# A change to a kernel

A Trainium2 kernel in raw Bass. Each change is traced through the code before it is run; then its result is given, and at the end why.

## The inputs

From the reference program:

~~~python
kernel_name = 'mk_sandwich_d1_jaxref_r4_856e08'
~~~

The reference program's inputs, by name, type and shape:

~~~text
L0_attn_hidden_states: float32 [4, 1024, 512]
L0_attn_W_in: float32 [512, 2048]
L0_attn_b_in: float32 [2048]
L0_attn_conv_w: float32 [4, 1024]
L0_attn_conv_b: float32 [1024]
L0_attn_W_x: float32 [1024, 160]
L0_attn_W_dt: float32 [128, 1024]
L0_attn_b_dt: float32 [1024]
L0_attn_W_out: float32 [1024, 512]
L0_attn_b_out: float32 [512]
L0_attn_a_log: float32 [1024, 16]
L0_attn_d_param: float32 [1024]
L0_ffn_SU_ug: float32 [512]
L0_ffn_SU_dp: float32 [2048]
L0_ffn_Wscale_ug: float32 [4096]
L0_ffn_Wscale_dp: float32 [512]
L0_ffn_W_up: float32 [2048, 512]
L0_ffn_W_gate: float32 [2048, 512]
L0_ffn_W_down: float32 [512, 2048]
~~~

## The kernel

This version passes the check below. Parts that the changes do not touch are left out, as marked.

~~~python
import concourse.bass as bass
from concourse import mybir
from contextlib import ExitStack
F32 = mybir.dt.float32
F32R = mybir.dt.float32r
ALU = mybir.AluOpType
ACT = mybir.ActivationFunctionType
P = 128
DM, DI, NST, DTR, KC = 512, 1024, 16, 128, 4
FF = 2048
BATCH, SEQ = 4, 1024
TOK = BATCH * SEQ
# ... lines 13 to 18 left out
KT = DM // P
DT = DI // P
HALO = KC - 1
def wait_first(eng, sem, value, passed):
    eng.wait_ge(sem, value)
    eng.sem_inc(passed, 1)
HT = FF // P
def fused_block(nc, x, W, scratch_bc, scratch_ug, scratch_wd, out):
# ... lines 27 to 47 left out
    with ExitStack() as once:
        once.enter_context(nc.sbuf_tensor("tail_pad0", [P, 8 * KT * T + 7 * T + 3 * TB * DM + TB * DI + DT * DM], F32))
        for place, i in enumerate((4, 5, None, 1, 2, 0, 3)):
# ... lines 51 to 56 left out
    with ctx:
# ... lines 58 to 61 left out
        def sem(name):
            return ctx.enter_context(nc.semaphore(name))
        wug = [sb(f"wug{i}", [P, 4, KT, P], F32R) for i in range(2)]
        wd = [sb(f"wd{i}", [P, 2, DM], F32R) for i in range(2)]
        fxT = [sb(f"fxT_{s}", [P, KT, T], F32R) for s in ("hi", "lo")]
# ... lines 67 to 84 left out
        RING = 4
# ... lines 86 to 117 left out
        da0 = sb("da0", [P, NST, DT])
        NQ, DQ = 4, DT // 4
        hT = pb("hT", [P, DI])
        da = [pb(f"decay{i}", [P, DQ, T]) for i in range(2)]
        pM = pb("pM", [P, 2, T])
        pF = pb("pF", [P, 2, T])
        pD = [pb(f"pD{i}", [P, DM]) for i in range(TB)]
        loaded = sem("loaded"); loaded_late = sem("loaded_late"); setup_d = sem("setup_d"); setup_p = sem("setup_p"); setup_a = sem("setup_a")
        x_in = sem("x_in"); res_in = [sem("res_in0"), sem("res_in1")]; out_stored = [sem("out_stored0"), sem("out_stored1")]
        w_piece = [sem(f"w_piece{i}") for i in range(RING)]
        ug_kept, wd_kept = ([sem(f"{name}_kept{i}") for i in range(len(KEPT))] for name in ("ug", "wd"))
        ug_in = [sem("ug_in0"), sem("ug_in1")]; wd_in = [sem("wd_in0"), sem("wd_in1")]
        stats_done, mv_done, veps_done, rstd_done, mrs_done, shift_done = (
            {w: sem(f"{name}_{w}_done") for w in NORMS} for name in ("stats", "mv", "veps", "rstd", "mrs", "shift"))
        xn_done = sem("xn_done"); fn_done = sem("fn_done"); on_done = sem("on_done"); zn_done = sem("zn_done")
        z_evac = sem("z_evac"); x2_done = sem("x2_done"); z_added = sem("z_added"); last_down = sem("last_down"); last_step = sem("last_step"); last_rstd = sem("last_rstd"); last_done = sem("last_done")
        da_zeroed = sem("da_zeroed"); halo_done = sem("halo_done")
        m_filled = sem("m_filled"); m_evac = sem("m_evac")
        tap_done = sem("tap_done"); tap_added = sem("tap_added"); conv_done = sem("conv_done"); gate_done = sem("gate_done")
        bc_stored = sem("bc_stored")
        bb_in = [sem("bb_in0"), sem("bb_in1")]
        delta_done = sem("delta_done"); u_done = sem("u_done")
        da_done = sem("da_done"); da0_raw = sem("da0_raw"); da0_done = sem("da0_done"); inject_done = sem("inject_done")
        prod_done = sem("prod_done"); dbx_done = sem("dbx_done"); half_done = sem("half_done"); scan_done = sem("scan_done")
        carry_done = sem("carry_done"); h_turned = sem("h_turned"); acc_done = sem("acc_done")
        x_turned = sem("x_turned"); xT_evac = sem("xT_evac"); fx_turned = sem("fx_turned"); fx_hi = sem("fx_hi"); fx_lo = sem("fx_lo")
        y_turned = sem("y_turned"); y_skip = sem("y_skip"); y_gated = sem("y_gated"); out_mm = sem("out_mm")
        ug_mm = sem("ug_mm"); tanh_done = sem("tanh_done"); silu_done = sem("silu_done"); p_done = sem("p_done")
        p_hi = sem("p_hi"); p_lo = sem("p_lo"); down_mm = sem("down_mm")
        NLOAD, NLATE = 11, 3
# ... lines 148 to 154 stand in the diff
        LAST = NCH + 2
        SPARE = (NCH - 2) * HT
        def chunk(c):
            return c if 0 <= c < NCH else None
        M_AFTER_FRONT = [("hid", i) for i in range(4)]
        M_DELTA = [("rows", 0), ("turn", 0)] + [("dt", i) for i in range(4)]
        M_FIRST = [("hid", 0), ("hid", 1), ("conv", 0), ("hid", 2), ("conv", 1), ("hid", 3), ("conv", 2), ("conv", 3)]
        M_SEQ = [(kind, 0, i) for kind, i in M_FIRST + M_DELTA]
        T_SEQ = [("x", 0, 0)]
        PIECES = [("hid", 0, dt) for dt in range(DT - len(w_first))]
        for c in range(LAST + 1):
            cur, front, back, ff = chunk(c), chunk(c + 1), chunk(c - 1), chunk(c - 2)
            if front is not None:
                M_SEQ += [("hid", front, i) for i in range(4)]
                T_SEQ += [("x", front, 0)]
                PIECES += [("hid", front, dt) for dt in range(DT)]
            if back is not None:
                M_SEQ += [("out", back, i) for i in range(TB)]
                T_SEQ += [("h", back, TB * (NST - 1))]
            if ff is not None:
                T_SEQ += [("f", ff, 0)]
            if back is not None:
                T_SEQ += [("h", back, TB * NST - 1), ("y", back, 0)]
            if cur is not None:
                M_SEQ += [("gate", cur, i) for i in range(2)]
                PIECES += [("gate", cur, dt) for dt in range(DT)]
                T_SEQ += [("h", cur, 0)]
            if back is not None:
                T_SEQ += [("y", back, 1)]
            if front is not None:
# ... lines 185 to 188 left out
        M_NO = {use: i for i, use in enumerate(M_SEQ)}
        T_NO = {use: i for i, use in enumerate(T_SEQ)}
        PIECE_NO = {use: i for i, use in enumerate(PIECES)}
# ... lines 192 to 197 left out
        def kept(no):
            j, ft = divmod(no, HT)
# ... lines 200 to 206 left out
        RING_NO = {no: i for i, no in enumerate(RINGED)}
# ... lines 208 to 214 left out
            return c % CPB == 0
        def save_no(c, n):
            return NST * sum(saves(i) for i in range(c)) + n + 1
        def decay_no(c):
            return sum(not restarts(i) for i in range(c + 1))
        def inject_no(c, part):
            return 2 * sum(not restarts(i) for i in range(c)) + part + 1
        def prod_no(c, i):
            return (NST + 1) * sum(not restarts(j) for j in range(c)) + i + 1
        PE_HID = {0: (0, range(0, 5)), 1: (0, range(5, 8)), 2: (1, range(0, 3)), 3: (1, range(3, 8)),
                  4: (2, range(0, 2)), 5: (2, range(2, 8)), 6: (3, range(0, 2)), 7: (3, range(2, 8))}
        PE_OUT = {8: range(0, 1), 9: range(1, 4), 10: range(4, 5), 11: range(5, 8), 12: range(8, 9), 13: range(9, 12),
                  14: range(12, 13), 15: range(13, 16)}
        PE_GATE = {16: (0, range(0, 2)), 17: (0, range(2, 8)), 18: (1, range(0, 2)), 19: (1, range(2, 8)),
                   28: (2, range(0, 2)), 29: (2, range(2, 8)), 30: (3, range(0, 2)), 31: (3, range(2, 8))}
        PE_XPROJ = {20: range(0, 4), 21: range(4, 12), 22: range(12, 16)}
        PE_DT = {24: 0, 25: 1, 26: 2, 27: 3}
        UG_SLOT = {2 + 2 * ft: ft for ft in range(HT - 1)}
        DOWN_SLOT = {7 + 2 * ft: ft for ft in range(HT - 3)}
        DOWN_LATE = {3: HT - 2, 5: HT - 1}
        ACT_HID = {2: 0, 4: 1, 6: 2, 8: 3}
        ACT_TAPS = {8: 0, 9: 1, 10: 2, 12: 3, 13: 4, 14: 5, 15: 6, 16: 7}
        DVE_OUT = {12: 0, 16: 1}
        ACT_GATE = {18: 0, 20: 1, 30: 2}
        ACT_DT = {25: 0, 26: 1, 27: 2, 28: 3}
        POOL_ADDS = {5: (0,), 6: (1, 2), 7: (3, 4), 8: (5, 6), 9: (7,)}
        GROUPS = ([("up", 0), ("down", 0), ("up", 1)] + [("down", q) for q in range(1, KT)] + [("up", q) for q in range(2, KT)]
                  + [("gate", q) for q in range(KT)])
        LAST_DOWN = max(g for g, (name, q) in enumerate(GROUPS) if name == "down")
        NTILE = KT * len(GROUPS)
# ... lines 245 to 250 stand in the diff
        def in_use(g):
            return [IN_BUF[i] for i in UG_GROUPS if i < g].count(IN_BUF[g])
        def next_in(g):
            return [i for i in UG_GROUPS if i > g and IN_BUF[i] == IN_BUF[g]][:1]
        def split_row(s, o):
            g, r = divmod(o, KT)
            t = split[f"{SETS[g]}_{s}"]
            return t[:, r, :].rearrange("p (a m) -> p a m", a=KT) if GROUPS[g][0] == "down" else t[:, :, :].rearrange("p a (k m) -> p k a m", k=KT)[:, r, :, :]
        def bank_tiles(o):
            return had_bank[o % len(had_bank)].rearrange("p (a m) -> p a m", a=KT)
        def had_scale(o):
            g, r = divmod(o, KT)
            return row_scale[:, KT * GROUPS[g][1] + r:KT * GROUPS[g][1] + r + 1] if GROUPS[g][0] == "down" else su_ug[:, r:r + 1]
        HAD_PE, HAD_EVAC, HAD_STORE, HAD_LOAD = ({(c, k): [] for c in range(2) for k in range(SLOTS)} for i in range(4))
        steps_of = lambda o: 2 if GROUPS[o // KT][0] == "down" else KT
        HAD_EVAC[0, 0] += [3]
        HAD_STORE[0, 1] += [0]
        HAD_LOAD[0, 0] += UG_GROUPS[1:2]
        todo = [(o, i) for o in range(KT, NTILE) for i in range(steps_of(o))]
        for c in range(2):
            for k in range(SLOTS):
                room = (4 if k == 0 or 8 <= k < 16 else 3 if 23 <= k < 28 else 2) if c == 0 else 2
                while room and todo:
                    o, i = todo.pop(0)
                    HAD_PE[c, k].append((o, i))
                    room -= 1
                    if i == steps_of(o) - 1:
                        at = divmod(SLOTS * c + k + 1, SLOTS)
                        HAD_EVAC[at].append(o)
                        if o % KT == KT - 1:
                            HAD_STORE[divmod(SLOTS * c + k + (1 if SETS[o // KT] == "r" else 2), SLOTS)].append(o // KT)
                            HAD_LOAD[at] += UG_GROUPS[3:5] if o // KT == LAST_DOWN else next_in(o // KT) if o // KT in UG_GROUPS else []
        DVE_COLS = 400
        TURNED = 14
        def scale_down(eng, i, cols, done):
# ... lines 286 to 288 left out
            eng.tensor_tensor(pong[:, tiles, cols], pong[:, tiles, cols],
                              wscale[:, :, cols].broadcast_to([P, TILES // 2, cols.stop - cols.start]), ALU.mult).then_inc(done, 1)
        def butterfly(eng, i, stride, cols, done, count):
# ... lines 292 to 295 left out
            eng.wait_ge(done, count)
            eng.tensor_tensor(d0, s0, s1, ALU.add).then_inc(done, 1)
            eng.tensor_tensor(d1, s0, s1, ALU.subtract).then_inc(done, 1)
        block = ctx.enter_context(nc.Block())
        def run(front0, slot):
            front0()
            for c in range(LAST + 1):
                for k in range(SLOTS):
# ... lines 304 to 307 left out
        def _(sp):
            def load_pieces(kind, j, pair):
                no = PIECE_NO[kind, j, 2 * pair]
                if no >= RING:
                    old = PIECES[no - RING]
                    wait_first(sp, m_filled, M_NO[old[0], old[1], old[2] // 2] + 1, sp_passed)
# ... lines 314 to 316 left out
            def load_x(j):
                if j:
                    wait_first(sp, x_turned, j, sp_passed)
                sp.dma_start(xb[:, :, :], rows_of(x, j)).then_inc(x_in, 16)
            def free_kept(i):
                wait_first(sp, y_gated, NCH - 1, sp_passed)
                if i in (1, 2, 3):
                    wait_first(sp, scan_done, NQ * NST * NCH, sp_passed)
                if i in (4, 5):
                    wait_first(sp, h_turned, TB * NST * NCH, sp_passed)
            def load_ug(j, ft):
                no = j * HT + ft
                if kept(no) is not None:
                    if second_use(no):
                        wait_first(sp, ug_mm, FIRST_USE + 1, sp_passed)
# ... lines 332 to 338 left out
                if i >= 2:
                    wait_first(sp, ug_mm, RINGED[i - 2] + 1, sp_passed)
                if no == 0:
                    for part in ("r_hi", "r_lo"):
                        wait_first(sp, had_stored[part], 16 * SETS.count("r"), sp_passed)
                sp.dma_start(wug[i % 2][:, :, :, :].bitcast(F32), scratch_ug[ft, :, :, :].rearrange("p s (k m) -> p s k m", k=KT)).then_inc(ug_in[i % 2], 16)
            def load_wd(j, ft):
                no = j * HT + ft
                if kept(no) is not None:
                    if second_use(no):
                        wait_first(sp, down_mm, FIRST_USE + 1, sp_passed)
# ... lines 350 to 355 left out
                if i >= 2:
                    wait_first(sp, down_mm, RINGED[i - 2] + 1, sp_passed)
                if no == 0:
                    wait_first(sp, had_mm, NTILE, sp_passed)
                sp.dma_start(wd[i % 2][:, :, :].bitcast(F32), scratch_wd[ft, :, :, :]).then_inc(wd_in[i % 2], 16)
            def store_bc(j):
                wait_first(sp, m_evac, M_NO["turn", j, 0] + 1, sp_passed)
                for tb in range(TB):
                    sp.dma_start(scratch_bc[j:j + 1, :, tb * P:(tb + 1) * P].rearrange("a n t -> (a n) t"),
                                 bc[2 * NST * tb:2 * NST * (tb + 1), :]).then_inc(bc_stored, 16)
            def b_rows(j, g):
                if g < 2:
                    wait_first(sp, bc_stored, 16 * TB * (j + 1), sp_passed)
                if NG * j + g >= 2:
                    wait_first(sp, dbx_done, j * NST + NBG * (g - 1), sp_passed)
                sp.dma_start(bb[g % 2][:, :, :],
                             scratch_bc[j:j + 1, NBG * g:NBG * (g + 1), :].broadcast_to([P, NBG, T])).then_inc(bb_in[g % 2], 16)
            def load_res(j):
                if j >= 2:
                    wait_first(sp, out_stored[j % 2], 16 * (j // 2), sp_passed)
                if j == 0:
                    wait_first(sp, had_stored["y_lo"], 16 * SETS.count("y"), sp_passed)
                sp.dma_start(xr[j % 2][:, :, :], rows_of(x, j)).then_inc(res_in[j % 2], 16)
            def store_last():
                for tb in range(TB):
                    wait_first(sp, last_done, tb + 1, sp_passed)
                    sp.dma_start(out[NCH - 1, tb * P:(tb + 1) * P, :], xr[(NCH - 1) % 2][:, tb, :]).then_inc(out_stored[(NCH - 1) % 2], 16)
            def store_out(j):
                if j == NCH - 1:
                    store_last()
                    return
                wait_first(sp, z_added, j + 1, sp_passed)
                sp.dma_start(rows_of(out, j), xr[j % 2][:, :, :]).then_inc(out_stored[j % 2], 16)
            def load_had(g):
                name, q = GROUPS[g]
                older = [i for i in UG_GROUPS if i < g and IN_BUF[i] == IN_BUF[g]]
                if older or IN_BUF[g]:
                    wait_first(sp, had_mm, KT * ((older[-1] if older else LAST_DOWN) + 1), sp_passed)
                sp.dma_start(had_in[IN_BUF[g]][:, :, :], W[f"W_{name}"].rearrange("(k p) f -> p k f", p=P)[:, :, DM * q:DM * (q + 1)]
# ... lines 395 to 402 stand in the diff
                    else:
                        dst = scratch_ug[KT * q:KT * (q + 1), :, 2 * (name == "gate") + s, :]
                    sp.dma_start(dst.rearrange("a p m -> p a m"), split[place][:, :, :].bitcast(F32)).then_inc(had_stored[place], 16)
            def load_down(i):
                tiles = slice(TILES // 2 * i, TILES // 2 * (i + 1))
                sp.dma_start(pong[:, tiles, :], W["W_down"].rearrange("(k p) m -> p k m", p=P)[:, tiles, :]).then_inc(down_in[i], 16)
            def load_out():
                for part in ("x_hi", "x_lo"):
                    wait_first(sp, had_stored[part], 16 * SETS.count("x"), sp_passed)
                sp.dma_start(w_out[:, :, :], W["W_out"].rearrange("(k p) n -> p k n", p=P)).then_inc(w_out_in, 16)
            def front0():
                load_x(0)
                for dst, src in ((ident[:, :], W["ident"]), (taps[:, :, :], W["conv_w"]), (b_in[:, :], W["b_in"]),
                                 (b_conv[:, :], W["conv_b"]), (b_dt[:, :], W["b_dt"]), (d_skip[:, :], W["d_param"]),
                                 (a_neg[:, :, :], W["a_log"]), (half_gate[:, :], W["Wscale_ug"]),
                                 (h128[0][:, :], W["h128"]), (su_ug[:, :], W["SU_ug"]), (su_dp[:, :], W["SU_dp"])):
                    sp.dma_start(dst, src).then_inc(loaded, 16)
                load_pieces("hid", 0, 0)
                load_pieces("hid", 0, 1)
                sp.dma_start(wscale[:, :, :], W["Wscale_dp"].rearrange("(a b n) -> a b n", a=1, b=1).broadcast_to([P, 1, DM])).then_inc(wscale_in, 16)
                load_down(0)
                for i in range(len(w_first)):
                    sp.dma_start(w_first[i][:, :, :], W["W_in"][DT - len(w_first) + i, :, :, :]).then_inc(w_first_in, 16)
                for dst, src in ((w_x[:, :, :], W["W_x"].rearrange("(k p) n -> p k n", p=P)), (w_dt[:, :], W["W_dt"]),
                                 (b_out[:, :], W["b_out"].rearrange("(a n) -> a n", a=1).broadcast_to([P, DM]))):
                    sp.dma_start(dst, src).then_inc(loaded_late, 16)
                load_x(1)
                load_down(1)
                load_had(0)
                load_pieces("hid", 1, 0)
# ... lines 433 to 435 left out
            def slot(c, k, cur, front, back, ff, fold):
# ... lines 437 to 457 left out
                for g in HAD_STORE.get((c, k), ()):
                    store_had(g)
                for g in HAD_LOAD.get((c, k), ()):
# ... lines 461 to 481 left out
        def _(pe):
# ... lines 483 to 538 left out
            def in_proj(kind, j, pair, steps):
                for i in steps:
                    a, kt = divmod(i, KT)
# ... lines 542 to 567 left out
            def x_proj(j, steps):
                for i in steps:
                    tb, dt = divmod(i, DT)
# ... lines 571 to 582 left out
                mm.then_inc(m_filled, 1)
            def dt_proj(j, pair):
                if dt_bank(j, pair) is pM:
                    begin_m(("dt", j, pair) if j or pair < 3 else ("dt", 0, 1))
                for a in range(2):
                    dt = 2 * pair + a
                    mm = pe.matmul(dt_bank(j, pair)[:, a, :], w_dt[:, dt * P:(dt + 1) * P], dtin[:, :], start=True, stop=True)
                mm.then_inc(m_filled, 1)
            def out_proj(j, steps):
                for i in steps:
                    tb, dt = divmod(i, DT)
                    if dt == 0:
                        begin_m(("out", j, tb))
                    if i == 0:
                        pe.wait_ge(y_gated, j + 1)
                        if j == 0:
                            pe.wait_ge(w_out_in, 16)
                    o = pM[:, :, :].rearrange("p a t -> p (a t)")
                    mm = pe.matmul(o, gate[:, dt, tb * P:(tb + 1) * P], w_out[:, dt, :], start=(dt == 0), stop=(dt == DT - 1))
                    if dt == DT - 1:
                        mm.then_inc(m_filled, 1)
            PASSES = ((0, 0), (0, 1), (1, 0))
            def up_gate(j, ft):
                no = j * HT + ft
                if kept(no) is None:
                    pe.wait_ge(ug_in[RING_NO[no] % 2], 16 * (RING_NO[no] // 2 + 1))
                else:
                    pe.wait_ge(ug_kept[kept(no)], 32 if second_use(no) else 16)
                if ft == 0:
                    pe.wait_ge(fx_lo, 2 * (j + 1))
# ... lines 613 to 619 stand in the diff
                    for kt in range(KT):
                        for i, (a, b) in enumerate(PASSES):
                            mm = pe.matmul(gate_up_bank(no)[:, which, :], ug_tile(no)[:, 2 * which + a, kt, :], fxT[b][:, kt, :],
                                           start=(kt == 0 and i == 0), stop=(kt == KT - 1 and i == len(PASSES) - 1))
                mm.then_inc(ug_mm, 1)
            def down(j, ft):
                no = j * HT + ft
                if kept(no) is None:
                    pe.wait_ge(wd_in[RING_NO[no] % 2], 16 * (RING_NO[no] // 2 + 1))
                else:
                    pe.wait_ge(wd_kept[kept(no)], 32 if second_use(no) else 16)
                pe.wait_ge(p_lo, no + 1)
                if ft == 0 and j:
                    pe.wait_ge(z_evac, TB * j)
                split = (prod_hi[no % 2], prod_lo[no % 2])
                for tb in range(TB):
                    for i, (a, b) in enumerate(PASSES):
                        mm = pe.matmul(pD[tb][:, :], split[a][:, tb * P:(tb + 1) * P], wd_tile(no)[:, b, :],
                                       start=(ft == 0 and i == 0), stop=(ft == HT - 1 and i == len(PASSES) - 1))
                    if no == NCH * HT - 1:
                        mm.then_inc(last_down, 1)
                if no < NCH * HT - 1:
                    mm.then_inc(down_mm, 1)
            def had(o, i):
                g, r = divmod(o, KT)
                if i == 0:
                    if o == 0:
                        pe.wait_ge(had_setup, 5)
                    if o == KT:
# ... lines 649 to 655 stand in the diff
                    src, last, minus = had_in[IN_BUF[g]][:, i, :], i == KT - 1, (r & i).bit_count() % 2
                else:
                    tile = KT * GROUPS[g][1] + r
                    src, last, minus = w_down[:, tile % (TILES // 2) + TILES // 2 * i, :], i == 1, tile // (TILES // 2) * i
                mm = pe.matmul(had_bank[o % len(had_bank)], h128[minus][:, :], src, start=(i == 0), stop=last)
                if last:
                    mm.then_inc(had_mm, 1)
            def slot(c, k, cur, front, back, ff, fold):
                in_slot(c, k, cur, front, back, ff, fold)
                if c != 1 or k < 4:
                    hadamard(c, k)
            def hadamard(c, k):
                for o, i in HAD_PE.get((c, k), ()):
                    had(o, i)
            def in_slot(c, k, cur, front, back, ff, fold):
                n, tb = divmod(k, 2)
                if cur is None and fold is not None and k < 4:
                    tail_slot(k, back, ff, fold)
                    return
                if k == 0:
                    if front is not None:
                        turn_x(front)
                    if fold is not None:
                        down(fold, HT - 3)
                    if back is not None:
                        turn_h(back, NST - 1, 0)
                    if fold is not None:
                        up_gate(fold, HT - 1)
                    return
                if k == 1:
# ... lines 686 to 716 left out
                if back is not None:
                    out_proj(back, PE_OUT.get(k, ()))
                if cur is not None and k in PE_GATE:
                    in_proj("gate", cur, *PE_GATE[k])
                if front is not None:
                    x_proj(front, PE_XPROJ.get(k, ()))
# ... lines 723 to 760 left out
                    else:
                        conv_first(pair)
                for i in range(KT):
                    had(0, i)
                pe.wait_ge(loaded_late, 16 * NLATE)
                x_proj(0, range(TB * DT))
                turn_rows(0)
                for pair in range(4):
                    dt_proj(0, pair)
                for o in range(1, KT):
                    for i in range(KT):
                        had(o, i)
            run(front0, slot)
        @block.scalar
        def _(act):
            def full(use):
                act.wait_ge(m_filled, M_NO[use] + 1)
            def normalise(w, dst, src, j, done):
                act.wait_ge(shift_done[w], j + 1)
                for tb in range(TB):
                    act.activation(dst[:, tb, :], src[:, tb, :], ACT.Identity, scale=rstd[w][:, tb:tb + 1],
                                   bias=shift[w][:, tb:tb + 1]).then_inc(done, 1)
            def xT(j):
                act.wait_ge(x_turned, j + 1)
                if j >= 2:
                    act.wait_ge(m_filled, M_NO["gate", j - 2, 3] + 1)
                act.activation(xnT[j % 2][:, :, :].rearrange("p k t -> p (k t)"), hT[:, :], ACT.Copy).then_inc(xT_evac, 1)
            def had_high(o):
                g, r = divmod(o, KT)
                act.wait_ge(had_mm, o + 1)
                if o == 0:
# ... lines 792 to 798 stand in the diff
                    act.wait_ge(had_mm, NTILE)
                if j:
                    act.wait_ge(ug_mm, HT * j)
                for i in range(2):
                    act.activation(fxT[0][:, 2 * i:2 * i + 2, :].rearrange("p k t -> p (k t)"), hT[:, i * DM:(i + 1) * DM],
                                   ACT.Copy).then_inc(fx_hi, 1)
            def hidden(j, pair):
                if pair == 0:
                    act.wait_ge(halo_done, j + 1)
                full(("hid", j, pair))
                for a in range(2):
                    dt = 2 * pair + a
                    e = act.activation(hid[:, dt, HALO:], pM[:, a, :], ACT.Identity, bias=b_in[:, dt:dt + 1])
                e.then_inc(m_evac, 1)
            def make_diag(pair):
                for dt in (2 * pair, 2 * pair + 1):
                    for k in range(KC):
                        e = act.activation(diag[:, dt, k, :], ident[:, :], ACT.Copy, scale=taps[:, dt, k:k + 1])
                e.then_inc(diag_done, 1)
            def conv_first(pair):
                full(("conv", 0, pair))
                for a in range(2):
                    dt = 2 * pair + a
                    e = act.activation(conv[0][:, dt, :], da[pair % 2][:, a, :], ACT.Identity, bias=b_conv[:, dt:dt + 1])
                e.then_inc(m_evac, 1)
            def conv_taps(j, dt):
                if dt == 0 and j >= 2:
                    act.wait_ge(y_gated, j - 1)
                act.wait_ge(m_evac, M_NO["hid", j, dt // 2] + 1)
                if DT * (j - 1) + dt >= 2:
                    act.wait_ge(tap_added, HALO * (DT * (j - 1) + dt - 1))
                act.activation(conv[j % 2][:, dt, :], hid[:, dt, HALO:], ACT.Identity, scale=taps[:, dt, HALO:HALO + 1],
                               bias=b_conv[:, dt:dt + 1])
                for k in range(HALO):
                    e = act.activation(tap[dt % 2][:, k, :], hid[:, dt, k:k + T], ACT.Copy, scale=taps[:, dt, k:k + 1])
# ... lines 834 to 840 left out
            def x_proj(j):
                full(("rows", j, 0))
                act.activation(dt_rows[:, :, :], pM[:, :, 0:DTR], ACT.Copy)
                act.activation(bcT[j % 2][:, :, :], pM[:, :, DTR:DTR + 2 * NST], ACT.Copy).then_inc(m_evac, 1)
            def turn_rows(j):
# ... lines 846 to 848 left out
                act.activation(bc[:, :], pM[0:TB * 2 * NST, 1, 0:P], ACT.Copy)
                act.activation(dtin[:, :], pM[:, 0, :], ACT.Copy).then_inc(m_evac, 1)
# ... lines 851 to 864 left out
            def exps(c, n, quarters):
                for q in quarters:
# ... lines 867 to 875 left out
                    for i in range(DQ):
                        dt = DQ * q + i
                        e = act.activation(da[q % 2][:, i, 1:], delta[c % 2][:, dt, 1:], ACT.Exp, scale=a_neg[:, dt, n:n + 1])
# ... lines 879 to 893 left out
            def tanh(j, ft):
# ... lines 895 to 898 left out
                act.activation(th[:, :], gate_up_bank(no)[:, 1, :], ACT.Tanh, scale=half_gate[:, HT + ft:HT + ft + 1]).then_inc(tanh_done, 1)
            def high(j, ft):
# ... lines 901 to 904 left out
                act.activation(prod_hi[no % 2][:, :], prod[no % 2][:, :], ACT.Copy).then_inc(p_hi, 1)
            def down_evac(j):
# ... lines 907 to 909 left out
                for tb in range(TB):
                    act.activation(fo[:, tb, :], pD[tb][:, :], ACT.Copy).then_inc(z_evac, 1)
            def slot(c, k, cur, front, back, ff, fold):
                n, s = divmod(k, 2)
                if cur is not None:
                    exps(cur, n, (2 * s, 2 * s + 1))
                for o in HAD_EVAC.get((c, k), ()):
# ... lines 917 to 994 left out
        def _(dve):
# ... lines 996 to 1015 left out
            def last_rows(tb):
# ... lines 1017 to 1021 left out
                dve.tensor_scalar(rows, rows, mrs["z"][:, tb:tb + 1], None, ALU.subtract).then_inc(last_done, 1)
# ... lines 1023 to 1034 left out
            def scan(c, n, q):
# ... lines 1036 to 1045 left out
                if q == 0 and NST * c + n >= 2:
                    dve.wait_ge(h_turned, TB * (NST * c + n - 1))
                    old, m = divmod(NST * c + n - 2, NST)
                    if saves(old):
                        dve.wait_ge(carry_done, save_no(old, m))
# ... lines 1051 to 1055 left out
            def add_h(c, n, tb):
                i = NST * TB * c + TB * n + tb
                cn = bcT[c % 2][:, tb, NST + n:NST + n + 1]
                dve.wait_ge(h_turned, i + 1)
                if c == 1 and n == 0 and tb == 0:
                    dve.wait_ge(had_stored["y_hi"], 16 * SETS.count("y"))
                if n == 0:
                    dve.tensor_scalar(acc[c % 2][:, tb, :], hT[:, :], cn, None, ALU.mult).then_inc(acc_done, 1)
                else:
                    dve.wait_ge(acc_done, i - TB + 1)
                    dve.scalar_tensor_tensor(acc[c % 2][:, tb, :], hT[:, :], cn, acc[c % 2][:, tb, :],
                                             ALU.mult, ALU.add).then_inc(acc_done, 1)
            def skip(j, i):
                dve.wait_ge(y_turned, DT // 4 * j + i + 1)
                for a in range(DT // 2):
                    dt = DT // 2 * i + a
                    dve.scalar_tensor_tensor(conv[j % 2][:, dt, :], conv[j % 2][:, dt, :], d_skip[:, dt:dt + 1],
                                             hT[:, a * T:(a + 1) * T], ALU.mult, ALU.add).then_inc(y_skip, 1)
            def f_low(j):
                for i in range(2):
                    dve.wait_ge(fx_hi, 2 * j + i + 1)
                    part = lambda t: t[:, 2 * i:2 * i + 2, :].rearrange("p k t -> p (k t)")
                    dve.tensor_tensor(part(fxT[1]), hT[:, i * DM:(i + 1) * DM], part(fxT[0]).bitcast(F32),
                                      ALU.subtract).then_inc(fx_lo, 1)
            def silu_up(j, ft):
                no = j * HT + ft
                dve.wait_ge(tanh_done, no + 1)
                if no >= 2:
                    dve.wait_ge(p_lo, no - 1)
                dve.scalar_tensor_tensor(prod[no % 2][:, :], th[:, :], 1.0, gate_up_bank(no)[:, 1, :], ALU.add, ALU.mult).then_inc(silu_done, 1)
                dve.wait_ge(silu_done, no + 1)
                dve.tensor_tensor(prod[no % 2][:, :], gate_up_bank(no)[:, 0, :], prod[no % 2][:, :], ALU.mult).then_inc(p_done, 1)
# ... lines 1088 to 1101 stand in the diff
                    x_stats(c + 2)
                if k == 29 and back is not None:
                    f_stats(back)
                if cur is not None:
                    scan(cur, n, 2 * tb)
                if k == 1:
                    if ff is not None:
                        f_low(ff)
                if k in (2, 3) and back is not None:
                    skip(back, k - 2)
                if k == 7 and fold is not None:
                    if fold < NCH - 1:
                        z_stats(fold)
                    else:
                        for tb in range(TB):
                            last_stats(tb)
                        for tb in range(TB):
                            last_rows(tb)
                if k == 13 and back is not None:
                    o_stats(back, 0)
                if k == 17 and back is not None:
                    o_stats(back, 1)
                if cur is not None:
                    scan(cur, n, 2 * tb + 1)
                if k == 1 and cur is None and fold is not None:
                    silu_up(fold, HT - 1)
                if n and cur is not None:
                    add_h(cur, n - 1, tb)
                elif n == 0 and back is not None:
                    add_h(back, NST - 1, tb)
                if back is not None and k in DVE_OUT:
# ... lines 1133 to 1137 left out
            def front0():
# ... lines 1139 to 1160 left out
                had_low(0)
# ... lines 1162 to 1165 left out
                for o in (1, 2):
                    had_low(o)
            run(front0, slot)
        @block.gpsimd
        def _(pool):
# ... lines 1171 to 1207 left out
            def inject(c, part):
                which = (slice(0, NST - 2), slice(NST - 2, NST))[part]
                pool.wait_ge(carry_done, save_no(c - 1, which.stop - 1))
                if part == 0:
                    pool.wait_ge(da0_done, decay_no(c))
                pool.tensor_tensor(da0[:, which, :], da0[:, which, :], carry[:, which, :], ALU.mult).then_inc(inject_done, 1)
            def product(c, n, tiles, done, count):
                g = n // NBG
                rows = bb[g % 2][:, n % NBG:n % NBG + 1, :].broadcast_to([P, tiles.stop - tiles.start, T])
                pool.tensor_tensor(dbx[n % 2][:, tiles, :], u[:, tiles, :], rows,
                                   ALU.mult).then_inc(done if restarts(c) else prod_done, 1)
# ... lines 1219 to 1222 left out
                pool.tensor_tensor(dbx[n % 2][:, tiles, 0], dbx[n % 2][:, tiles, 0], da0[:, n, tiles], ALU.add).then_inc(done, 1)
# ... lines 1224 to 1247 left out
                    return
                pool.wait_ge(delta_done, c)
                pool.wait_ge(dbx_done, NST * c)
                if decay_no(c) == 1:
                    pool.wait_ge(setup_d, 2)
                pool.tensor_tensor(da0[:, :, :], a_neg[:, :, :].rearrange("p d n -> p n d"),
                                   delta[c % 2][:, :, 0:1].rearrange("p d a -> p a d").broadcast_to([P, NST, DT]),
                                   ALU.mult).then_inc(da0_raw, 1)
            def gating(j):
                pool.wait_ge(y_skip, DT * (j + 1))
                pool.wait_ge(gate_done, j + 1)
                pool.tensor_tensor(gate[:, :, :], conv[j % 2][:, :, :], gate[:, :, :], ALU.mult).then_inc(y_gated, 1)
            def add_taps(j, dt):
                pool.wait_ge(tap_done, DT * (j - 1) + dt + 1)
                for k in range(HALO):
                    no = HALO * (DT * (j - 1) + dt) + k
                    if k:
                        pool.wait_ge(tap_added, no)
                    pool.tensor_tensor(conv[j % 2][:, dt, :], conv[j % 2][:, dt, :], tap[dt % 2][:, k, :], ALU.add).then_inc(tap_added, 1)
            def low(j, ft):
                no = j * HT + ft
                pool.wait_ge(p_hi, no + 1)
                if no >= 2:
                    pool.wait_ge(down_mm, no - 1)
                pool.tensor_tensor(prod_lo[no % 2][:, :], prod[no % 2][:, :], prod_hi[no % 2][:, :].bitcast(F32),
                                   ALU.subtract).then_inc(p_lo, 1)
            def add_out(j):
                pool.wait_ge(on_done, TB * (j + 1))
                pool.wait_ge(res_in[j % 2], 16 * (j // 2 + 1))
                pool.tensor_tensor(xr[j % 2][:, :, :], xr[j % 2][:, :, :], ob[:, :, :], ALU.add).then_inc(x2_done, 1)
# ... lines 1278 to 1283 stand in the diff
                n = k // 2
                if cur is not None:
                    if n == 0:
                        first_product(cur, 1)
                    else:
                        b_times_u(cur, n)
                if fold is not None and n in (1, 2):
                    low(fold, HT - 3 + n)
                if n == 2 and cur is not None and not restarts(cur):
                    inject(cur, 1)
                if ff is not None and n >= 3:
                    low(ff, n - 3)
                if n == 3 and back is not None:
                    gating(back)
                if n == 5 and fold is not None:
                    if fold < NCH - 1:
                        moments("z", fold)
                    else:
                        for tb in range(TB):
                            last_moments(tb)
                if front is not None:
                    for dt in POOL_ADDS.get(n, ()):
                        add_taps(front, dt)
                if n == 9:
                    if front is not None and chunk(c + 2) is not None:
                        halo(c + 2)
                    if fold is not None and fold < NCH - 1:
                        add_z(fold)
                if back is not None:
                    if n == 10:
                        moments("o", back)
                    if n == 12:
                        add_out(back)
                    if n == 15:
# ... lines 1318 to 1323 stand in the diff
                        first_product(front, 0)
                    if ff is not None:
                        low(ff, HT - 3)
            def front0():
                pool.memset(hid[:, :, 0:HALO], 0.0).then_inc(halo_done, 1)
                pool.memset(half[:, :], -0.5).then_inc(setup_p, 1)
                pool.memset(carry[:, :, :], 0.0).then_inc(setup_p, 1)
                pool.wait_ge(setup_p, 2)
                moments("x", 0)
                theirs = slice(DVE_COLS, DM)
                for i in range(2):
                    scale_down(pool, i, theirs, turned_pool)
                    for at, stride in enumerate((1, 2, 4)):
                        butterfly(pool, i, stride, theirs, turned_pool, 7 * i + 1 + 2 * at)
                moments("x", 1)
                first_product(0, 0)
                pool.wait_ge(m_filled, M_NO["conv", 0, 3] + 1)
                halo(1)
            run(front0, slot)
_INS = ['L0_attn_hidden_states', 'L0_attn_W_in', 'L0_attn_b_in', 'L0_attn_conv_w', 'L0_attn_conv_b', 'L0_attn_W_x',
        'L0_attn_W_dt', 'L0_attn_b_dt', 'L0_attn_W_out', 'L0_attn_b_out', 'L0_attn_a_log', 'L0_attn_d_param',
        'L0_ffn_SU_ug', 'L0_ffn_SU_dp', 'L0_ffn_Wscale_ug', 'L0_ffn_Wscale_dp', 'L0_ffn_W_up', 'L0_ffn_W_gate',
        'L0_ffn_W_down']
def kernel(**inputs):
    import numpy as np
    import concourse.bacc as bacc
    from concourse.bass_utils import run_bass_kernel_spmd
    nc = bacc.Bacc("TRN2", target_bir_lowering=False, num_devices=1, dynamic_dma_scratch_size=1024)
    arrays, W = {}, {}
    def give(name, a):
        a = np.ascontiguousarray(a)
# ... lines 1355 to 1384 left out
~~~

## The check

Each version is built for the chip and then run in the instruction-level simulator with its race detector on. The run must end, and the outputs must be finite and agree with the reference within bounds. A version can fail by a data race, a semaphore race, a deadlock, NaN or inf, wrong values, a read of memory that it has not written, or a refusal by the build. The simulator fills memory that was never written with NaN and refuses most reads of bytes that still belong to an earlier tile.

## Change 1, to the kernel above

~~~diff
--- before.py
+++ after.py
@@ -148,7 +148,7 @@
         w_out_in = sem("w_out_in"); down_in = [sem("down_in0"), sem("down_in1")]; wscale_in = sem("wscale_in")
         had_loaded = [sem(f"had_loaded{i}") for i in range(len(had_in))]
         had_setup = sem("had_setup"); w_first_in = sem("w_first_in"); diag_done = sem("diag_done"); turned_dve = sem("turned_dve"); turned_pool = sem("turned_pool")
-        had_mm = sem("had_mm"); had_hi = sem("had_hi"); had_lo = sem("had_lo")
+        had_mm = sem("had_mm"); had_hi = sem("had_hi"); had_lo = sem("had_lo"); had_raw = sem("had_raw"); had_sub = sem("had_sub")
         had_stored = {name: sem(f"had_stored_{name}") for name in split}
         sp_passed, dve_passed, pool_passed = (sem(f"{e}_passed") for e in ("sp", "dve", "pool"))
         SLOTS = 2 * NST
@@ -245,6 +245,12 @@
         UG_GROUPS = [g for g, (name, q) in enumerate(GROUPS) if name != "down"]
         SETS = ["x" if g % 2 == 0 else "y" for g in range(8)] + ["r"] * (len(GROUPS) - 8)
         had_bank = [t[:, :, :].rearrange("p a t -> p (a t)") for t in (pF,)] + [t[:, :] for t in pD]
+        POOL_LO = [o for o in range(KT, NTILE) if o % KT in (0, 2)]
+        DVE_LO = [o for o in range(NTILE) if o not in POOL_LO]
+        def made(table, o):
+            return sum(1 for i in table if i <= o)
+        def first_of(table, g):
+            return next(i for i in table if i // KT == g)
         def split_use(g):
             return SETS[:g].count(SETS[g])
         IN_BUF = dict(zip(UG_GROUPS, (0, 0, 0, 1, 2, 0, 1, 2)))
@@ -395,8 +401,13 @@
                              ).then_inc(had_loaded[IN_BUF[g]], 16)
             def store_had(g):
                 name, q = GROUPS[g]
-                for s, (part, done) in enumerate((("hi", had_hi), ("lo", had_lo))):
-                    wait_first(sp, done, KT * (g + 1), sp_passed)
+                for s, part in enumerate(("hi", "lo")):
+                    if part == "hi":
+                        wait_first(sp, had_hi, KT * (g + 1), sp_passed)
+                    else:
+                        wait_first(sp, had_lo, made(DVE_LO, KT * g + KT - 1), sp_passed)
+                        if g:
+                            wait_first(sp, had_sub, made(POOL_LO, KT * g + KT - 1), sp_passed)
                     place = f"{SETS[g]}_{part}"
                     if name == "down":
                         dst = scratch_wd[KT * q:KT * (q + 1), :, s, :]
@@ -613,7 +624,8 @@
                 if no:
                     pe.wait_ge(p_done, bank_users(no))
                 else:
-                    pe.wait_ge(had_lo, NTILE)
+                    pe.wait_ge(had_lo, len(DVE_LO))
+                    pe.wait_ge(had_raw, len(POOL_LO))
                 if no == SPARE + 1:
                     pe.wait_ge(scan_done, NQ * NST * NCH)
                 for which in (1, 0):
@@ -649,7 +661,11 @@
                         pe.wait_ge(turned_dve, TURNED)
                         pe.wait_ge(turned_pool, TURNED)
                     if o >= len(had_bank):
-                        pe.wait_ge(had_lo, o - len(had_bank) + 1)
+                        old = o - len(had_bank)
+                        if old in POOL_LO:
+                            pe.wait_ge(had_raw, made(POOL_LO, old))
+                        else:
+                            pe.wait_ge(had_lo, made(DVE_LO, old))
                     if g in UG_GROUPS and r == 0:
                         pe.wait_ge(had_loaded[IN_BUF[g]], 16 * (in_use(g) + 1))
                 if g in UG_GROUPS:
@@ -792,7 +808,10 @@
                     act.wait_ge(had_setup, 5)
                 if r == 0 and split_use(g):
                     act.wait_ge(had_stored[f"{SETS[g]}_hi"], 16 * split_use(g))
+                    act.wait_ge(had_stored[f"{SETS[g]}_lo"], 16 * split_use(g))
                 act.activation(split_row("hi", o), bank_tiles(o), ACT.Copy, scale=had_scale(o)).then_inc(had_hi, 1)
+                if o in POOL_LO:
+                    act.activation(split_row("lo", o).bitcast(F32), bank_tiles(o), ACT.Copy, scale=had_scale(o)).then_inc(had_raw, 1)
             def f_hi(j):
                 act.wait_ge(fx_turned, j + 1)
                 if j == 0:
@@ -1088,14 +1107,15 @@
             def had_low(o):
                 g, r = divmod(o, KT)
                 dve.wait_ge(had_hi, o + 1)
-                if r == 0 and split_use(g):
+                if o == first_of(DVE_LO, g) and split_use(g):
                     dve.wait_ge(had_stored[f"{SETS[g]}_lo"], 16 * split_use(g))
                 dve.scalar_tensor_tensor(split_row("lo", o), bank_tiles(o), had_scale(o), split_row("hi", o).bitcast(F32),
                                          ALU.mult, ALU.subtract).then_inc(had_lo, 1)
             def slot(c, k, cur, front, back, ff, fold):
                 in_slot(c, k, cur, front, back, ff, fold)
                 for o in HAD_EVAC.get((c, k), ()):
-                    had_low(o)
+                    if o in DVE_LO:
+                        had_low(o)
             def in_slot(c, k, cur, front, back, ff, fold):
                 n, tb = divmod(k, 2)
                 if k == 19 and chunk(c + 2) is not None:
@@ -1278,6 +1298,10 @@
             def add_z(j):
                 pool.wait_ge(zn_done, TB * (j + 1))
                 pool.tensor_tensor(xr[j % 2][:, :, :], xr[j % 2][:, :, :], fo[:, :, :], ALU.add).then_inc(z_added, 1)
+            def had_difference(o):
+                pool.wait_ge(had_raw, made(POOL_LO, o))
+                pool.tensor_tensor(split_row("lo", o), split_row("lo", o).bitcast(F32), split_row("hi", o).bitcast(F32),
+                                   ALU.subtract).then_inc(had_sub, 1)
             def slot(c, k, cur, front, back, ff, fold):
                 if k % 2:
                     return
@@ -1318,6 +1342,10 @@
                         moments("f", back)
                 if n == 13 and chunk(c + 2) is not None:
                     moments("x", c + 2)
+                for at in (SLOTS * c + k - 1, SLOTS * c + k):
+                    for o in HAD_EVAC.get(divmod(at, SLOTS), ()):
+                        if o in POOL_LO:
+                            had_difference(o)
                 if n == NST - 1:
                     if front is not None:
                         decay0(front)
~~~

### Trace

1. The hunks, in order.
   - Two semaphores are added: had_raw and had_sub.
   - Tables POOL_LO and DVE_LO are added, with `made` and `first_of`.
   - `store_had`: the lo store waits on had_lo and had_sub with new counts.
   - `up_gate` at no=0 waits had_lo 26 and had_raw 22 in place of had_lo 48.
   - `had` on PE: the bank reuse wait is split between had_raw and had_lo.
   - `had_high` on ACT gains a wait for the stored lo part, and writes a raw scaled copy into lo for POOL_LO tiles.
   - `had_low` on DVE moves its stored wait to the first DVE tile of each group and skips Pool tiles.
   - Pool gains `had_difference`, in place on lo, run in even slots for two slots' lists.

2. Tables. KT=4 and GROUPS has 12 entries, so NTILE=48. POOL_LO takes r=0 and r=2 of groups 1..11: 22 tiles. DVE_LO has 4+22=26. `len(DVE_LO)` and `len(POOL_LO)` match what can be posted. `first_of(DVE_LO, g)` is r=1 for g≥1.

3. Slots. pM is [P,2,T] and is viewed as DM=512 columns, so T=256, TB=2 and had_bank has 3 banks. Cumulative steps in c=0: k0:4, k7:18, k15:50, k22:64, k27:79, k31:87; then 2 per slot. Evacuation slots (global):
   - g1: 1,1,2,3, store 4.
   - g2: 5,7,9,10, store 11.
   - g3: 10,11,11,12, store 13.
   - g4: 12,13,13,14, store 15.
   - g5: 14,15,15,16, store 17.
   - g6: 17,19,21,23, store 24.
   - g7: 25,26,27,29, store 30.
   - g8: 31,33,35,37, store 37.
   - g9: 39,41,43,45, store 45.
   - g11 ends at 61.

4. Does Pool cover every tile? Even slot k handles k-1 and k. Tile 32 (slot 31) falls to Pool at c=1, k=0 through divmod(31,32)=(0,31). At c=0, k=0, divmod(-1,32) gives (-1,31), absent from the table. Tile 46 evacuates at 59 and runs at Pool 60. All 22 are covered once, in increasing order, so the `made(POOL_LO, o)` counts fit.

5. PE bank reuse. For o=3..6, old=0..3 are DVE tiles: had_lo 1..4. For o=7, old=4: had_raw ≥ 1. The raw copy is ACT's last read of that bank, and the hi copy stands before it on the same ACT queue, which the Trainium skill's PSUM page calls strict FIFO. DVE no longer reads such a bank. For o=8, old=5: had_lo ≥ 5, and had_low(5) itself waited had_hi ≥ 6. No two engines meet in one bank.

6. Can Pool read hi or raw lo too early? `pool.wait_ge(had_raw, made(POOL_LO, o))` is posted by the raw copy, after hi(o) in the ACT stream. The existing `x_proj` likewise posts once for two activations. Both inputs are SBUF, so the rule that GpSimd cannot touch PSUM is kept. Each core works on its own partitions, and the input was made by ACT under a semaphore.

7. Can a lo or hi row be overwritten before its readers finish? ACT at r=0 of a reused set waits for hi and lo stored. The lo store waited had_sub, so Pool's reads of hi and writes of lo are finished. DVE's first write is r=1, after its own stored wait. Row slices for different r are disjoint in both layouts.

8. First use of a lo buffer by ACT instead of DVE, tiles 4 and 32: could earlier DVE use of those bytes be unordered? ACT waits had_mm(o+1). PE's tile 4 waited had_lo ≥ 2 and tile 32 waited for old=29, a DVE tile. Earlier DVE work is therefore behind that chain. The overlay map itself is left out.

9. Later owners. `load_res` waits y_lo, and `load_out` and `load_ug` wait both parts. `add_h` at c=1, n=0 waits only `had_stored["y_hi"]`, which needs had_hi and not had_sub, though Pool now reads y_hi. The last such read is tile 30, evacuated at 27, difference at Pool slot 28. Does DVE in slot 34 follow it? add_h waits `h_turned` for chunk 1, which comes from scans over dbx of chunk 1. Pool posts those products later in its queue than slot 28 (it still does b_times_u(0,15) at slot 30). The scan's own wait lines are left out, but a scan must consume dbx. The order holds through the product chain.

10. Deadlock over the new stored-lo wait. ACT 12 (tile 16) needs SP 11, which needs Pool 10. ACT 14 needs SP 13 and Pool 12; ACT 17 needs SP 15 and Pool 14; ACT 25 needs SP 17 and Pool 16; ACT 39 needs SP 37 and Pool 36; ACT 47 needs SP 45 and Pool 44. Every chain goes backward. Pool's taps there: n=8 adds taps 5 and 6, made at ACT 14 and 15, before 25. Could SP stall the rows Pool needs? SP 17 already waited DVE tile 23 in slot 16, whose slot scans n=8 first, so it already depended on Pool's product of slot 16. The same holds for 13/12, 30/28 and 61/60.

11. Does Pool's wait on had_raw in slot k stall something ACT needs? Pool issues the product of n before the difference; ACT's exps in slot k need scans of earlier quarters only. `had_mm` for that tile comes from PE slot k-1 or k-2. No cycle shows.

12. Semaphore races: had_raw is posted by ACT only, had_sub by Pool only, had_lo by DVE only, in order. A further store on the same set cannot start before ACT has passed its stored wait, since it needs newer had_hi counts. Named semaphores total under the 256 on the core, of which some are reserved.

13. Values and legality. Raw is written through `.bitcast(F32)`, unrounded; hi is the same as before; the subtraction gives scale*x - hi rounded into the lo tile's type, as DVE did. Shapes are [P,a,m] on all operands. The Pool form is that of `low`. SP's g=0 case skips had_sub, and made(POOL_LO,3)=0 agrees.

14. Left-out lines could hold another wait on had_lo with an old count; no printed line shows one. The riskiest new access is Pool's read of y_hi against DVE's chunk 1 accumulator. The later Pool products needed before `dve.wait_ge(h_turned, i + 1)` close it. The forecast is a pass.

Verdict before the run: it passes the check (chance of passing: 85 in 100).

### Result

The version passed the check. It also gave the right result on a Trainium2 chip.

## Why change 1 passed

A near version failed with a data race:

~~~text
RaceCondition: Single-core race (core 0)
WRITE(had_x_hi) without proper synchronization with prior op READ(had_x_hi) which is Pool instruction #51, but this WRITE is only synchronized with Pool instructions through #50.
Prior Instruction I-33032 :  PL TensorTensor wait:S[had_raw]>=4 out=[dt.float32r@had_x_lo_set+256:[[2048, 128], [512, 4], [1, 128]]] in=[dt.float32@had_x_lo_set+256:[[2048, 128], [512, 4], [1, 128]], dt.float32@had_x_hi_set+256:[[2048, 128], [512, 4], [1, 128]]] op=AluOpType.subtract  update:S[had_sub]++1
[cut]
~~~

From that version to this one:

~~~diff
--- before.py
+++ after.py
@@ -809,8 +809,7 @@
                 if r == 0 and split_use(g):
                     act.wait_ge(had_stored[f"{SETS[g]}_hi"], 16 * split_use(g))
+                    act.wait_ge(had_stored[f"{SETS[g]}_lo"], 16 * split_use(g))
                 act.activation(split_row("hi", o), bank_tiles(o), ACT.Copy, scale=had_scale(o)).then_inc(had_hi, 1)
                 if o in POOL_LO:
-                    if o == first_of(POOL_LO, g) and split_use(g):
-                        act.wait_ge(had_stored[f"{SETS[g]}_lo"], 16 * split_use(g))
                     act.activation(split_row("lo", o).bitcast(F32), bank_tiles(o), ACT.Copy, scale=had_scale(o)).then_inc(had_raw, 1)
             def f_hi(j):
~~~

The easiest place to break was Pool's new read of the hi buffer in `had_difference`. Before ACT reuses a set it now waits, ahead of the hi write, for `had_stored[f"{SETS[g]}_lo"]`. The lo store behind that count first waits `had_sub` at `made(POOL_LO, KT * g + KT - 1)`, so Pool's reads are complete.

The near version placed this wait after the hi write. There the write waited only for the stored hi part, which rests on `had_hi` and says nothing of Pool. The message names the reader, I-33032, with `had_raw` >= 4. The fourth entry of POOL_LO is tile 10 (4, 6, 8, 10): group 2, r = 2, set x, offset 256. The printed part does not name the writing instruction. Likely it is ACT's hi write of tile 16, the first of group 4, the next x group. That group is a "down" one, so its row 0 covers elements 0 to 511 and overlaps offset 256.

In this version tile 16 waits for `had_stored` of x_lo at 32. That needs group 2's lo store, hence `had_sub` >= 4. The deciding rule comes from the code and the message: a store of hi orders the store's own read, but not a read of the same bytes by Pool that nothing waited for before the store covers.

The trace in hindsight. Step 7 decided it: "The lo store waited had_sub, so Pool's reads of hi and writes of lo are finished." That is the order whose loss the near version's message shows. Step 10 lists the reuse waits of groups 4, 5, 6, 7, 9 and 10. Groups 2, 3 and 11 are missing, and they also look backward: tile 12 at 10 needs SP 4 and Pool 2, tile 44 at 55 needs SP 53 and Pool 52, and group 2 needs no Pool work. Steps 8, 9, 11 and 14 lean on left-out lines: the overlay map, the scan's waits, the waits in `exps`, and possible further waits on `had_lo`. The simulator pass settles those doubts for its race and deadlock checks, and the chip gave the right result.

To carry over. When part of a computation moves to another engine that reads a shared buffer in place, check that the buffer's next writer waits, before its first write, on a count that includes the new reader, not only on the store of that buffer.
